# Pool start-up credits, row-halo clearing and end-of-kernel load waits in a fused neighbourhood-attention and three-convolution kernel

A Trainium2 kernel in raw Bass, reviewed for correctness before it was run.

## The reference

~~~python
import numpy as np
import jax
import jax.numpy as jnp
def _softmax(x, axis=-1):
    return jax.nn.softmax(x, axis=axis)
def _gelu(x):
    return jax.nn.gelu(x, approximate=True)
def _silu(x):
    return jax.nn.silu(x)
def _sigmoid(x):
    return jax.nn.sigmoid(x)
def _layernorm(x, axis=-1, eps=1e-5):
    m = jnp.mean(x, axis=axis, keepdims=True)
    v = jnp.var(x, axis=axis, keepdims=True)
    return (x - m) / jnp.sqrt(v + eps)
def _scatter_add(tgt, idx, src, axis=0):
    return tgt.at[idx].add(src)
def _segment_sum(src, seg, n):
    return jax.ops.segment_sum(src, seg, n)
kernel_name = 'mk_conv_seq_d1_conv_nhwc64_566d78'
def setup_inputs(seed: int = 0):
    np.random.seed(seed)
    _w = jnp.asarray
    def _rec_inputs():
        import jax
        import jax.numpy as jnp
        _gk = jax.random.key(seed)
        x = 7.22e-05 + 1 * jax.random.normal(jax.random.fold_in(_gk, 1), (8, 128, 128, 64), jnp.float32)
        return x
    x = _rec_inputs()
    def _L0_conv_setup():
        import jax, jax.numpy as jnp
        import numpy as np
        KR = 3
        def _neighborhood(x):
            B, H, W, C = x.shape
            xp = jnp.pad(x, ((0, 0), (1, 1), (1, 1), (0, 0)))
            views = [xp[:, 1 + i:1 + i + H, 1 + j:1 + j + W, :] for i in (-1, 0, 1) for j in (-1, 0, 1)]
            return jnp.stack(views, axis=3)
        def _conv(x, w, b):
            return jax.lax.conv_general_dilated(x, w, window_strides=(1, 1), padding='SAME', dimension_numbers=('NHWC', 'HWIO', 'NHWC')) + b
        key = jax.random.key(seed)
        ks = jax.random.split(key, 10)
        B, H, W, D = (8, 128, 128, 64)
        g = lambda k, shape, fan: jax.random.normal(k, shape, jnp.float32) * np.float32(1.0 / np.sqrt(fan))
        return {'x': jax.random.normal(ks[0], (B, H, W, D), jnp.float32), 'Q_P': g(ks[1], (D, D), D), 'K_P': g(ks[2], (D, D), D), 'V_P': g(ks[3], (D, D), D), 'ff1_kernel': g(ks[4], (3, 3, D, D), 9 * D), 'ff1_bias': jax.random.normal(ks[5], (D,), jnp.float32) * 0.01, 'ff2_kernel': g(ks[6], (3, 3, D, 2 * D), 9 * D), 'ff2_bias': jax.random.normal(ks[7], (2 * D,), jnp.float32) * 0.01, 'ff3_kernel': g(ks[8], (3, 3, 2 * D, D), 9 * 2 * D), 'ff3_bias': jax.random.normal(ks[9], (D,), jnp.float32) * 0.01}
    _L0_conv_all = _L0_conv_setup()
    _L0_conv_in = {k: v for k, v in _L0_conv_all.items() if k in ('Q_P', 'K_P', 'V_P', 'ff1_kernel', 'ff1_bias', 'ff2_kernel', 'ff2_bias', 'ff3_kernel', 'ff3_bias', )}
    del _L0_conv_all
    return {
        "x": x,
        "L0_conv_Q_P": _L0_conv_in["Q_P"],
        "L0_conv_K_P": _L0_conv_in["K_P"],
        "L0_conv_V_P": _L0_conv_in["V_P"],
        "L0_conv_ff1_kernel": _L0_conv_in["ff1_kernel"],
        "L0_conv_ff1_bias": _L0_conv_in["ff1_bias"],
        "L0_conv_ff2_kernel": _L0_conv_in["ff2_kernel"],
        "L0_conv_ff2_bias": _L0_conv_in["ff2_bias"],
        "L0_conv_ff3_kernel": _L0_conv_in["ff3_kernel"],
        "L0_conv_ff3_bias": _L0_conv_in["ff3_bias"],
    }
def reference(x, L0_conv_Q_P, L0_conv_K_P, L0_conv_V_P, L0_conv_ff1_kernel, L0_conv_ff1_bias, L0_conv_ff2_kernel, L0_conv_ff2_bias, L0_conv_ff3_kernel, L0_conv_ff3_bias):
    import jax
    import jax.numpy as jnp
    def _L0_conv_ref(x, Q_P, K_P, V_P, ff1_kernel, ff1_bias, ff2_kernel, ff2_bias, ff3_kernel, ff3_bias):
        import jax, jax.numpy as jnp
        import numpy as np
        KR = 3
        def _neighborhood(x):
            B, H, W, C = x.shape
            xp = jnp.pad(x, ((0, 0), (1, 1), (1, 1), (0, 0)))
            views = [xp[:, 1 + i:1 + i + H, 1 + j:1 + j + W, :] for i in (-1, 0, 1) for j in (-1, 0, 1)]
            return jnp.stack(views, axis=3)
        def _conv(x, w, b):
            return jax.lax.conv_general_dilated(x, w, window_strides=(1, 1), padding='SAME', dimension_numbers=('NHWC', 'HWIO', 'NHWC')) + b
        B, H, W, D = x.shape
        stk = _neighborhood(x)
        mask = _neighborhood(jnp.ones((B, H, W, 1), x.dtype))
        mask = mask[..., 0]
        q = jnp.einsum('bhwd,de->bhwe', x, Q_P)
        k = jnp.einsum('bhwkd,de->bhwke', stk, K_P)
        v = jnp.einsum('bhwkd,de->bhwke', stk, V_P)
        scores = jnp.einsum('bhwke,bhwe->bhwk', k, q) * mask
        alpha = jax.nn.softmax(scores, axis=-1)
        attn = jnp.einsum('bhwk,bhwke->bhwe', alpha, v)
        t = x + attn
        t_in = t
        t = jax.nn.relu(_conv(t, ff1_kernel, ff1_bias))
        t = jax.nn.relu(_conv(t, ff2_kernel, ff2_bias))
        t = jax.nn.relu(_conv(t, ff3_kernel, ff3_bias))
        return t_in + t
    def _gn(v, G=32, eps=1e-5):
        B_, H_, W_, C_ = v.shape
        g = v.reshape(B_, H_, W_, G, C_ // G)
        m = jnp.mean(g, axis=(1, 2, 4), keepdims=True)
        s = jnp.var(g, axis=(1, 2, 4), keepdims=True)
        return ((g - m) / jnp.sqrt(s + eps)).reshape(v.shape)
    def _ln_c(v, eps=1e-6):
        m = jnp.mean(v, axis=-1, keepdims=True)
        s = jnp.var(v, axis=-1, keepdims=True)
        return (v - m) / jnp.sqrt(s + eps)
    def _ln_t(v, eps=1e-5):
        m = jnp.mean(v, axis=-1, keepdims=True)
        s = jnp.var(v, axis=-1, keepdims=True)
        return (v - m) / jnp.sqrt(s + eps)
    def _to_tokens(v):
        B_, H_, W_, C_ = v.shape
        return v.reshape(B_, H_ * W_, C_)
    def _from_tokens(t, like):
        return t.reshape(like.shape)
    x = _L0_conv_ref(x, L0_conv_Q_P, L0_conv_K_P, L0_conv_V_P, L0_conv_ff1_kernel, L0_conv_ff1_bias, L0_conv_ff2_kernel, L0_conv_ff2_bias, L0_conv_ff3_kernel, L0_conv_ff3_bias)
    return x
_drawn_inputs = setup_inputs
def setup_inputs(seed=0):
    import zlib
    import numpy as np
    out = dict(_drawn_inputs(seed))
    spreads = {}
    factors = {'L0_conv_ff1_bias': 21.716, 'L0_conv_ff2_bias': 8.0, 'L0_conv_ff3_bias': 8.0}
    for name, (base, spread) in spreads.items():
        noise = np.random.default_rng([zlib.crc32(name.encode()), seed]).standard_normal(out[name].shape)
        drawn = base * np.exp(spread * noise) if base else spread * noise
        out[name] = jnp.asarray(drawn.astype(out[name].dtype))
    for name, factor in factors.items():
        out[name] = (out[name] * factor).astype(out[name].dtype)
    return out
~~~

## The kernel before

This version failed with a data race:

~~~text
RaceCondition: Single-core race (core 0)
WRITE(th) without proper synchronization with prior op WRITE(th) which is Pool instruction #5, but this WRITE is only synchronized with Pool instructions through #4.
Prior Instruction I-3324 :  PL Memset wait:S[zeroed]>=1 out=[dt.float32@th_set:[[1300, 128], [1, 130]]] mode=Const constant=0  update:S[t_halo]++1
Current Instruction I-3325 :  PL Memset out=[dt.float32@th_set:[[1300, 128], [1, 130]]] mode=Const constant=0  update:S[u_halo]+=2
~~~

~~~python
from contextlib import ExitStack
import concourse.bass as bass
from concourse import mybir
import numpy as np
F32 = mybir.dt.float32
F32R = mybir.dt.float32r
BF16 = mybir.dt.bfloat16
ALU = mybir.AluOpType
ACT = mybir.ActivationFunctionType
AX_X = mybir.AxisListType.X
IMAGES, H, W, C = 8, 128, 128, 64
PAIRS = IMAGES // 2
BAND = 8
BANDS = H // BAND
STEPS = BANDS + 1
PATCH = 8
HALO = PATCH + 2
KEYS = HALO * HALO
PATCHES = W // PATCH
GROUP = 4
GROUPS = PATCHES // GROUP
HALF = PATCHES // 2
WP = W + 2
RP = BAND // 2
LOADS = PAIRS * BANDS + 3
NEG = -3.0e38
TILES = 8
SPLITS = 6
def build(nc, x_bands, x_keys, qt2, kt, vbd, w1, w2, w3, b1, b2, b3, window, eye, eye16, out):
    with ExitStack() as ctx:
        def sb(name, shape, dt):
            return ctx.enter_context(nc.sbuf_tensor(name, shape, dt))
        def pb(name, shape):
            return ctx.enter_context(nc.psum_tensor(name, shape, F32))
        def sem(name):
            return ctx.enter_context(nc.semaphore(name))
        qt_sb = sb("qt_sb", [C, 128], F32)
        kt_sb = sb("kt_sb", [C, C], F32)
        qk = sb("qk", [128, 128], F32)
        v_sb = sb("v_sb", [128, 128], F32)
        w_raw = [sb(f"w{i + 1}_raw", [128, n, 128], F32) for i, n in enumerate((6, 12, 12))]
        w1h = sb("w1h", [128, 6, 128], F32R)
        w1l = sb("w1l", [128, 6, 128], F32R)
        w2h = sb("w2h", [128, 12, 128], F32R)
        w2l = sb("w2l", [128, 12, 128], F32R)
        w3h = sb("w3h", [128, 12, 128], F32R)
        w3l = sb("w3l", [128, 12, 128], F32R)
        bias = sb("bias", [128, 3], F32)
        window_sb = sb("window_sb", [128, KEYS], BF16)
        eye_sb = sb("eye_sb", [128, 128], F32)
        eye16_sb = sb("eye16_sb", [128, 128], BF16)
        xc = sb("xc", [128, 2, HALO, WP], F32)
        xk = sb("xk", [KEYS, 2, PATCHES, 128], F32)
        rbd = sb("rbd", [128, 2, PATCHES, 2, C], F32)
        negmax = sb("negmax", [128, 2, GROUP], F32)
        expsum = sb("expsum", [128, 2, GROUP], F32)
        expinv = sb("expinv", [128, 2, GROUP], F32)
        prob = sb("prob", [128, 2, GROUP, KEYS], F32)
        probt = sb("probt", [KEYS, 2, GROUP, 128], F32)
        y = sb("y", [128, 2, HALF, C], F32)
        tf = sb("tf", [128, 2, 2, RP + 2, W], F32)
        th = sb("th", [128, 2, RP + 1, WP], F32R)
        tl = sb("tl", [128, 2, RP + 1, WP], F32R)
        zeros = sb("zeros", [128, 4 * WP], F32)
        relu = sb("relu", [128, 2, RP, W], F32)
        uh = sb("uh", [128, 2, RP + 1, WP], F32R)
        ul = sb("ul", [128, 2, RP + 1, WP], F32R)
        vh = sb("vh", [128, 2, BAND + 3, WP], F32R)
        vl = sb("vl", [128, 2, BAND + 3, WP], F32R)
        z = sb("z", [128, 2, RP, W], F32)
        o_sb = sb("o_sb", [128, 2, RP, W], F32)
        conv_bank = [pb(f"conv_bank{i}", [128, RP, W]) for i in range(2)]
        score_bank = [pb(f"score_bank{i}", [128, 512]) for i in range(2)]
        turn_bank = [pb(f"turn_bank{i}", [128, GROUP, 128]) for i in range(2)]
        mix_bank = pb("mix_bank", [128, GROUP, 128])
        proj_bank = pb("proj_bank", [128, HALF, PATCH, PATCH])
        const_in = sem("const_in")
        w_in = [sem(f"w{i}_in") for i in (1, 2, 3)]
        w_high = sem("w_high")
        w_split = sem("w_split")
        zeroed = sem("zeroed")
        qk_done = sem("qk_done")
        qk_ready = sem("qk_ready")
        xc_in = [sem(f"xc{i}_in") for i in range(2)]
        xk_in = [sem(f"xk{i}_in") for i in range(2)]
        proj_done = sem("proj_done")
        r_ready = sem("r_ready")
        scores_done = sem("scores_done")
        max_done = sem("max_done")
        exp_done = sem("exp_done")
        inv_done = sem("inv_done")
        prob_ready = sem("prob_ready")
        turned = sem("turned")
        probt_ready = sem("probt_ready")
        mixed = sem("mixed")
        y_ready = sem("y_ready")
        t_ready = sem("t_ready")
        th_ready = sem("th_ready")
        tl_ready = sem("tl_ready")
        t_halo = sem("t_halo")
        u_halo = sem("u_halo")
        v_halo = sem("v_halo")
        carried = sem("carried")
        tile_done = sem("tile_done")
        tile_read = sem("tile_read")
        low_ready = sem("low_ready")
        o_ready = sem("o_ready")
        sent = [sem(f"sent{i}") for i in range(2)]
        block = ctx.enter_context(nc.Block())
        def schedule(eng, step):
            with eng.Fori(0, PAIRS) as p:
                g0, b0, q0 = p * STEPS, p * BANDS, p * (BANDS // 2)
                step(g0, 0, b0 + 1, q0, 1, True)
                with eng.Fori(0, (BANDS - 2) // 2) as h:
                    for j in range(2):
                        step(g0 + h * 2 + (1 + j), 1 + j, b0 + h * 2 + (2 + j), q0 + h + 1, j, True)
                step(g0 + (BANDS - 1), BANDS - 1, b0 + BANDS, q0 + BANDS // 2, 0, False)
                step(g0 + BANDS, BANDS, b0 + BANDS, q0 + BANDS // 2, 0, True)
        def pairs1(k):
            if k == 0:
                return [(slice(0, 128), 1, RP), (slice(C, 128), 0, 1)]
            return [(slice(0, C), 0, 1)] if k == BANDS else [(slice(0, 128), 0, RP)]
        def pairs2(k):
            return (1, RP) if k == 0 else (0, 1) if k == BANDS else (0, RP)
        def pairs3(k):
            return (2, RP) if k == 0 else (0, 2) if k == BANDS else (0, RP)
        def v_rows(t, i, even, lo, hi):
            first = 4 - even
            return t[:, i, first + 2 * lo:first + 2 * hi - 1:2, 1:1 + W]
        @block.sync
        def _(sp):
            for dst, src in ((qt_sb, qt2), (kt_sb, kt), (v_sb, vbd), (window_sb, window), (eye_sb, eye),
                             (eye16_sb, eye16)):
                sp.dma_start(dst[:], src).then_inc(const_in, 16)
            for i, src in enumerate((b1, b2, b3)):
                sp.dma_start(bias[:, i:i + 1], src).then_inc(const_in, 16)
            def load_xc(b, par):
                sp.dma_start(xc[:, par], x_bands[b]).then_inc(xc_in[par], 16)
            def load_xk(b, par):
                sp.dma_start(xk[:, par], x_keys[b]).then_inc(xk_in[par], 16)
            load_xc(0, 0)
            load_xk(0, 0)
            load_xc(1, 1)
            for i, src in enumerate((w1, w2, w3)):
                sp.dma_start(w_raw[i][:], src).then_inc(w_in[i], 16)
            load_xk(1, 1)
            sp.wait_ge(mixed, GROUPS)
            load_xk(2, 0)
            sp.wait_ge(t_ready, 2)
            load_xc(2, 0)
            def step(G, k, b, q, par, att):
                if att:
                    sp.wait_ge(mixed, b * GROUPS + GROUPS)
                    load_xk(b + 2, par)
                lo, hi = pairs3(k)
                for i in range(2):
                    if att and i == 1:
                        sp.wait_ge(t_ready, b * 2 + 2)
                        load_xc(b + 2, par)
                    sp.wait_ge(o_ready, G * 2 + (i + 1))
                    sp.dma_start(out[i, :, G, lo:hi], o_sb[:, i, lo:hi]).then_inc(sent[i], 16)
            schedule(sp, step)
            for i in range(2):
                sp.wait_ge(sent[i], 16 * PAIRS * STEPS)
        @block.tensor
        def _(pe):
            def proj(weights, moving):
                nc.tensor.matmul(proj_bank[:], weights, moving, start=True, stop=True).then_inc(proj_done, 1)
            def r_product(b, par, half):
                if not isinstance(b, int):
                    pe.wait_ge(t_ready, b * 2 - (1 - half))
                elif b:
                    pe.wait_ge(t_ready, b * 2 - (1 - half))
                elif half:
                    pe.wait_ge(r_ready, 1)
                band = xc[:, par, 1:1 + BAND, 1 + half * 64:65 + half * 64]
                proj(qk[:], band.rearrange("c r (a s) -> c a r s", s=PATCH))
            def v_product(b, half):
                pe.wait_ge(y_ready, b * GROUPS + 2 * (half + 1))
                pe.wait_ge(r_ready, b * 2 + (half + 2))
                proj(v_sb[:], y[:, half])
            def scores(b, par, g):
                pe.wait_ge(r_ready, b * 2 + (g // 2 + 1))
                if not (isinstance(b, int) and g < 2):
                    pe.wait_ge(exp_done, b * GROUPS + (g - 1))
                bank = score_bank[g % 2][:, 0:GROUP * KEYS].rearrange("q (a n) -> q a n", n=KEYS)
                nc.tensor.matmul(bank, eye16_sb[:],
                                 window_sb[:].rearrange("q (o n) -> q o n", o=1).broadcast_to([128, GROUP, KEYS]),
                                 start=True, stop=False)
                for a in range(GROUP):
                    patch = g * GROUP + a
                    last = nc.tensor.matmul(bank[:, a], rbd[:, par, patch],
                                            xc[:, par, :, patch * PATCH:patch * PATCH + HALO],
                                            start=False, stop=a == GROUP - 1)
                last.then_inc(scores_done, 1)
            def turn(b, g):
                pe.wait_ge(prob_ready, b * GROUPS + (g + 1))
                if not (isinstance(b, int) and g < 2):
                    pe.wait_ge(probt_ready, b * GROUPS + (g - 1))
                for a in range(GROUP):
                    last = nc.tensor.transpose(turn_bank[g % 2][0:KEYS, a], prob[:, g % 2, a], eye_sb[:])
                last.then_inc(turned, 1)
            def mix(b, q, par, g):
                if g == 0:
                    pe.wait_ge(xk_in[par], q * 16 + 16)
                pe.wait_ge(probt_ready, b * GROUPS + (g + 1))
                if not (isinstance(b, int) and g == 0):
                    pe.wait_ge(y_ready, b * GROUPS + g)
                for a in range(GROUP):
                    last = nc.tensor.matmul(mix_bank[:, a], xk[:, par, g * GROUP + a], probt[:, g % 2, a],
                                            start=True, stop=True)
                last.then_inc(mixed, 1)
            def accumulate(G, j, products, part=0, of=1):
                lo, hi = products[0][2], products[0][3]
                if part == 0:
                    pe.wait_ge(tile_read, G * TILES + (j + 1))
                n = len(products)
                for i in range(n * part // of, n * (part + 1) // of):
                    weights, moving, _, _ = products[i]
                    last = nc.tensor.matmul(conv_bank[j % 2][:, lo:hi], weights, moving,
                                            start=i == 0, stop=i == n - 1)
                if part == of - 1:
                    last.then_inc(tile_done, 1)
            def passes(taps, wh, wl, xh, xl, lo, hi):
                found = []
                for weights, data in ((wh, xh), (wh, xl), (wl, xh)):
                    for n, rows, col in taps:
                        found.append((weights[:, n], data(rows, col), lo, hi))
                return found
            def conv1(i, lo, hi):
                taps = [(s * 3 + c, s, c) for s in range(2) for c in range(3)]
                at = lambda t: lambda s, c: t[:, i, lo + s:hi + s, c:c + W]
                return passes(taps, w1h, w1l, at(th), at(tl), lo, hi)
            def conv2(i, even, lo, hi):
                taps = [((2 * even + s) * 3 + c, s, c) for s in range(2) for c in range(3)]
                at = lambda t: lambda s, c: t[:, i, lo + s:hi + s, c:c + W]
                return passes(taps, w2h, w2l, at(uh), at(ul), lo, hi)
            def conv3(i, lo, hi):
                taps = [(s * 3 + c, s, c) for s in range(4) for c in range(3)]
                at = lambda t: lambda s, c: t[:, i, 2 * lo + s:2 * hi + s - 1:2, c:c + W]
                return passes(taps, w3h, w3l, at(vh), at(vl), lo, hi)
            pe.wait_ge(const_in, 16 * 9)
            nc.tensor.matmul(score_bank[0][:, 0:C], qt_sb[:], kt_sb[:], start=True, stop=True).then_inc(qk_done, 1)
            pe.wait_ge(qk_ready, 1)
            pe.wait_ge(xc_in[0], 16)
            for half in range(2):
                r_product(0, 0, half)
            scores(0, 0, 0)
            scores(0, 0, 1)
            turn(0, 0)
            scores(0, 0, 2)
            turn(0, 1)
            mix(0, 0, 0, 0)
            scores(0, 0, 3)
            turn(0, 2)
            mix(0, 0, 0, 1)
            v_product(0, 0)
            turn(0, 3)
            mix(0, 0, 0, 2)
            pe.wait_ge(xc_in[1], 16)
            r_product(1, 1, 0)
            mix(0, 0, 0, 3)
            v_product(0, 1)
            r_product(1, 1, 1)
            pe.wait_ge(w_split, 3)
            def step(G, k, b, q, par, att):
                lo, hi = (0, 1) if k == BANDS else (0, RP)
                pe.wait_ge(tl_ready, b * 2)
                pe.wait_ge(t_halo, G + 1)
                accumulate(G, 0, conv1(0, lo, hi))
                if att:
                    scores(b, par, 0)
                accumulate(G, 1, conv1(1, lo, hi))
                if att:
                    scores(b, par, 1)
                    turn(b, 0)
                pe.wait_ge(low_ready, G * SPLITS + 3)
                accumulate(G, 2, conv2(0, 0, *pairs2(k)))
                if att:
                    scores(b, par, 2)
                    turn(b, 1)
                    mix(b, q, par, 0)
                accumulate(G, 3, conv2(0, 1, *pairs2(k)))
                if att:
                    scores(b, par, 3)
                    turn(b, 2)
                    mix(b, q, par, 1)
                pe.wait_ge(low_ready, G * SPLITS + 4)
                accumulate(G, 4, conv2(1, 0, *pairs2(k)))
                if att:
                    v_product(b, 0)
                    turn(b, 3)
                    mix(b, q, par, 2)
                accumulate(G, 5, conv2(1, 1, *pairs2(k)))
                if att:
                    pe.wait_ge(xc_in[1 - par], (q + (1 + par)) * 16)
                    r_product(b + 1, 1 - par, 0)
                    mix(b, q, par, 3)
                pe.wait_ge(low_ready, G * SPLITS + 6)
                accumulate(G, 6, conv3(0, *pairs3(k)))
                if att:
                    v_product(b, 1)
                pe.wait_ge(low_ready, G * SPLITS + 8)
                accumulate(G, 7, conv3(1, *pairs3(k)), 0, 2)
                if att:
                    r_product(b + 1, 1 - par, 1)
                accumulate(G, 7, conv3(1, *pairs3(k)), 1, 2)
            schedule(pe, step)
        @block.scalar
        def _(act):
            def exps(b, g):
                act.wait_ge(max_done, b * GROUPS + (g + 1))
                for a in range(GROUP):
                    last = nc.scalar.activation(prob[:, g % 2, a], score_bank[g % 2][:, a * KEYS:(a + 1) * KEYS],
                                                ACT.Exp, bias=negmax[:, g % 2, a:a + 1],
                                                accum_out=expsum[:, g % 2, a:a + 1])
                last.then_inc(exp_done, 1)
            def keep_y(b, g):
                act.wait_ge(mixed, b * GROUPS + (g + 1))
                half, a = g // 2, (g % 2) * GROUP
                nc.scalar.copy(y[0:C, half, a:a + GROUP], mix_bank[0:C, :, 0:C])
                nc.scalar.copy(y[C:128, half, a:a + GROUP], mix_bank[C:128, :, C:128]).then_inc(y_ready, 1)
            def t_high(G, b, par, half):
                act.wait_ge(t_ready, b * 2 + (half + 1))
                if half == 0 and G is not None:
                    act.wait_ge(t_halo, G + 2)
                nc.scalar.copy(th[:, :, 1:RP + 1, 1 + 64 * half:65 + 64 * half],
                               tf[:, par, :, 2:RP + 2, 64 * half:64 * half + 64]).then_inc(th_ready, 1)
            def relu_twice(G, j, stage, regions, high):
                act.wait_ge(tile_done, G * TILES + (j + 1))
                act.wait_ge(low_ready, G * SPLITS + (j + 1))
                for parts, lo, hi in regions:
                    nc.scalar.activation(relu[parts, j % 2, lo:hi], conv_bank[j % 2][parts, lo:hi], ACT.Relu,
                                         bias=bias[parts, stage:stage + 1])
                for parts, lo, hi in regions:
                    last = nc.scalar.activation(high(parts, lo, hi), conv_bank[j % 2][parts, lo:hi], ACT.Relu,
                                                bias=bias[parts, stage:stage + 1])
                last.then_inc(tile_read, 1)
            def relu_last(G, i, lo, hi):
                act.wait_ge(tile_done, G * TILES + (7 + i))
                nc.scalar.activation(z[:, i, lo:hi], conv_bank[i][:, lo:hi], ACT.Relu,
                                     bias=bias[:, 2:3]).then_inc(tile_read, 1)
            act.wait_ge(const_in, 16 * 9)
            exps(0, 0)
            exps(0, 1)
            exps(0, 2)
            keep_y(0, 0)
            exps(0, 3)
            for g in range(1, 4):
                keep_y(0, g)
            act.wait_ge(zeroed, 1)
            for half in range(2):
                t_high(None, 0, 0, half)
            def step(G, k, b, q, par, att):
                def u(i):
                    act.wait_ge(u_halo, G * 2 + (i + 1))
                    relu_twice(G, i, 0, pairs1(k), lambda parts, lo, hi: uh[parts, i, 1 + lo:1 + hi, 1:1 + W])
                def v(i, even):
                    act.wait_ge(v_halo, G * 2 + (i + 1))
                    relu_twice(G, 2 + 2 * i + even, 1, [(slice(0, 128), *pairs2(k))],
                               lambda parts, lo, hi: v_rows(vh, i, even, lo, hi))
                u(0)
                if att:
                    exps(b, 0)
                u(1)
                if att:
                    exps(b, 1)
                v(0, 0)
                if att:
                    exps(b, 2)
                    keep_y(b, 0)
                v(0, 1)
                if att:
                    exps(b, 3)
                    keep_y(b, 1)
                v(1, 0)
                if att:
                    keep_y(b, 2)
                v(1, 1)
                if att:
                    keep_y(b, 3)
                    t_high(G, b, par, 0)
                relu_last(G, 0, *pairs3(k))
                if att:
                    t_high(G, b, par, 1)
                relu_last(G, 1, *pairs3(k))
            schedule(act, step)
        @block.vector
        def _(dve):
            def keep_r(par, half, use):
                dve.wait_ge(proj_done, use + 1)
                patches = slice(half * HALF, half * HALF + HALF)
                src = proj_bank[:].rearrange("c a r s -> c a (r s)")
                nc.vector.tensor_copy(rbd[0:C, par, patches, 0], src[0:C])
                nc.vector.tensor_copy(rbd[C:128, par, patches, 1], src[C:128]).then_inc(r_ready, 1)
            def max_scores(b, g):
                dve.wait_ge(scores_done, b * GROUPS + (g + 1))
                nc.vector.tensor_reduce(negmax[:, g % 2],
                                        score_bank[g % 2][:, 0:GROUP * KEYS].rearrange("q (a n) -> q a n", n=KEYS),
                                        AX_X, ALU.max, negate=True).then_inc(max_done, 1)
            def norm(b, g):
                dve.wait_ge(exp_done, b * GROUPS + (g + 1))
                nc.vector.reciprocal(expinv[:, g % 2], expsum[:, g % 2]).then_inc(inv_done, 1)
                dve.wait_ge(inv_done, b * GROUPS + (g + 1))
                inv = expinv[:, g % 2].rearrange("q (a o) -> q a o", o=1).broadcast_to([128, GROUP, KEYS])
                nc.vector.tensor_tensor(prob[:, g % 2], prob[:, g % 2], inv, ALU.mult).then_inc(prob_ready, 1)
            def keep_turned(b, g):
                dve.wait_ge(turned, b * GROUPS + (g + 1))
                nc.vector.tensor_copy(probt[:, g % 2], turn_bank[g % 2][0:KEYS]).then_inc(probt_ready, 1)
            def add_x(G, b, par, half, use):
                dve.wait_ge(proj_done, use + 1)
                if half == 0 and G is not None:
                    dve.wait_ge(carried, G + 1)
                for i in range(2):
                    src = slice(i * C, i * C + C)
                    for odd in range(2):
                        o = tf[odd * C:odd * C + C, par, i, 2:RP + 2, 64 * half:64 * half + 64]
                        a = proj_bank[src, :, odd::2, :].rearrange("c a r s -> c r a s")
                        x = xc[src, par, 1 + odd:1 + BAND:2, 1 + 64 * half:65 + 64 * half]
                        last = nc.vector.tensor_tensor(o.rearrange("c r (a s) -> c r a s", s=PATCH), a,
                                                       x.rearrange("c r (a s) -> c r a s", s=PATCH), ALU.add)
                last.then_inc(t_ready, 1)
            def t_low(b, par, half):
                dve.wait_ge(th_ready, b * 2 + (half + 1))
                cols = slice(1 + 64 * half, 65 + 64 * half)
                nc.vector.tensor_tensor(tl[:, :, 1:RP + 1, cols],
                                        tf[:, par, :, 2:RP + 2, 64 * half:64 * half + 64],
                                        th[:, :, 1:RP + 1, cols].bitcast(F32), ALU.subtract).then_inc(tl_ready, 1)
            for t in (th, tl, uh, ul, vh, vl):
                nc.vector.memset(t[:].bitcast(F32), 0.0)
            nc.vector.memset(zeros[:], 0.0)
            nc.vector.memset(tf[:], 0.0)
            nc.vector.memset(rbd[:], 0.0)
            nc.vector.memset(qk[:], 0.0).then_inc(zeroed, 1)
            dve.wait_ge(zeroed, 1)
            dve.wait_ge(qk_done, 1)
            nc.vector.tensor_copy(qk[0:C, 0:C], score_bank[0][0:C, 0:C])
            nc.vector.tensor_copy(qk[C:128, C:128], score_bank[0][C:128, 0:C]).then_inc(qk_ready, 1)
            for half in range(2):
                keep_r(0, half, half)
            def split(i, high, low):
                dve.wait_ge(w_in[i], 16)
                nc.vector.tensor_copy(high[:], w_raw[i][:]).then_inc(w_high, 1)
                dve.wait_ge(w_high, i + 1)
                nc.vector.tensor_tensor(low[:], w_raw[i][:], high[:].bitcast(F32), ALU.subtract).then_inc(w_split, 1)
            max_scores(0, 0)
            max_scores(0, 1)
            norm(0, 0)
            keep_turned(0, 0)
            norm(0, 1)
            max_scores(0, 2)
            keep_turned(0, 1)
            norm(0, 2)
            max_scores(0, 3)
            keep_turned(0, 2)
            norm(0, 3)
            keep_turned(0, 3)
            add_x(None, 0, 0, 0, 2)
            keep_r(1, 0, 3)
            add_x(None, 0, 0, 1, 4)
            keep_r(1, 1, 5)
            for half in range(2):
                t_low(0, 0, half)
            for i, (high, low) in enumerate(((w1h, w1l), (w2h, w2l), (w3h, w3l))):
                split(i, high, low)
            def step(G, k, b, q, par, att):
                def low(j, regions, high_part, low_part):
                    dve.wait_ge(tile_read, G * TILES + (j + 3))
                    for region in regions:
                        parts, lo, hi = region
                        last = nc.vector.tensor_tensor(low_part(*region), relu[parts, j % 2, lo:hi],
                                                       high_part(*region).bitcast(F32), ALU.subtract)
                    last.then_inc(low_ready, 1)
                def u(i):
                    at = lambda t: lambda parts, lo, hi: t[parts, i, 1 + lo:1 + hi, 1:1 + W]
                    low(i, pairs1(k), at(uh), at(ul))
                def v(i, even):
                    at = lambda t: lambda parts, lo, hi: v_rows(t, i, even, lo, hi)
                    low(2 + 2 * i + even, [(slice(0, 128), *pairs2(k))], at(vh), at(vl))
                def finish(i):
                    lo, hi = pairs3(k)
                    dve.wait_ge(tile_read, G * TILES + (9 + i))
                    dve.wait_ge(carried, G + 1)
                    dve.wait_ge(sent[i], G * 16)
                    nc.vector.tensor_tensor(o_sb[:, i, lo:hi], z[:, i, lo:hi], tf[:, k % 2, i, lo:hi],
                                            ALU.add).then_inc(o_ready, 1)
                u(0)
                if att:
                    max_scores(b, 0)
                    norm(b, 0)
                u(1)
                if att:
                    max_scores(b, 1)
                    keep_turned(b, 0)
                    norm(b, 1)
                v(0, 0)
                if att:
                    max_scores(b, 2)
                    keep_turned(b, 1)
                    norm(b, 2)
                v(0, 1)
                if att:
                    max_scores(b, 3)
                    keep_turned(b, 2)
                    norm(b, 3)
                v(1, 0)
                if att:
                    add_x(G, b, par, 0, b * 4 + 2)
                    keep_turned(b, 3)
                v(1, 1)
                if att:
                    keep_r(1 - par, 0, b * 4 + 3)
                    t_low(b, par, 0)
                finish(0)
                if att:
                    add_x(G, b, par, 1, b * 4 + 4)
                    t_low(b, par, 1)
                    keep_r(1 - par, 1, b * 4 + 5)
                finish(1)
            schedule(dve, step)
        @block.gpsimd
        def _(pool):
            def zero(tile):
                return nc.gpsimd.memset(tile.bitcast(F32), 0.0)
            def copy(dst, src):
                none = zeros[:, 0:int(np.prod(dst.shape[1:]))]
                if len(dst.shape) == 3:
                    none = none.rearrange("c (a b) -> c a b", a=dst.shape[1])
                if len(dst.shape) == 4:
                    none = none.rearrange("c (i a b) -> c i a b", i=dst.shape[1], a=dst.shape[2])
                return nc.gpsimd.tensor_tensor(dst, src, none, ALU.add)
            pool.wait_ge(zeroed, 1)
            zero(th[:, 0, 0]).then_inc(t_halo, 1)
            zero(th[:, 0, 0]).then_inc(u_halo, 2)
            zero(th[:, 0, 0]).then_inc(v_halo, 2)
            zero(th[:, 0, 0]).then_inc(tile_read, 2)
            zero(th[:, 0, 0]).then_inc(low_ready, 2)
            def step(G, k, b, q, par, att):
                pool.wait_ge(o_ready, G * 2)
                pool.wait_ge(t_ready, b * 2)
                copy(tf[:, k % 2, :, 0:2], tf[:, 1 - k % 2, :, RP:RP + 2]).then_inc(carried, 1)
                pool.wait_ge(tile_done, G * TILES + 2)
                for t in (th, tl):
                    if k == BANDS:
                        last = copy(t[:, :, 0], zeros[:, 0:2 * WP].rearrange("c (i w) -> c i w", i=2))
                    else:
                        last = copy(t[:, :, 0], t[:, :, RP])
                    if k == BANDS - 1:
                        last = zero(t[:, :, 1])
                last.then_inc(t_halo, 1)
                for i in range(2):
                    pool.wait_ge(tile_done, G * TILES + (4 + 2 * i))
                    for t in (uh, ul):
                        last = copy(t[:, i, 0], t[:, i, RP])
                        if k == BANDS:
                            last = zero(t[0:C, i, 1])
                        if k == BANDS - 1:
                            last = zero(t[C:128, i, 1])
                    last.then_inc(u_halo, 1)
                for i in range(2):
                    pool.wait_ge(tile_done, G * TILES + (7 + i))
                    for t in (vh, vl):
                        last = copy(t[:, i, 0:3], t[:, i, BAND:BAND + 3])
                        if k == BANDS:
                            last = zero(t[:, i, 4])
                        if k == BANDS - 1:
                            last = zero(t[:, i, 5])
                    last.then_inc(v_halo, 1)
            schedule(pool, step)
def kernel(**inputs):
    import concourse.bacc as bacc
    from concourse.bass_utils import run_bass_kernel_spmd
    given = {n.removeprefix("L0_conv_"): np.asarray(a) for n, a in inputs.items()}
    f32 = np.float32
    padded = np.zeros((PAIRS, 2, H + 2, WP, C), f32)
    padded[:, :, 1:-1, 1:-1] = given["x"].reshape(2, PAIRS, H, W, C).swapaxes(0, 1)
    x_bands = np.zeros((LOADS, 128, HALO, WP), f32)
    x_keys = np.zeros((LOADS, HALO, HALO, PATCHES, 2, C), f32)
    for n in range(PAIRS * BANDS):
        p, row = n // BANDS, n % BANDS * BAND
        band = padded[p, :, row:row + HALO]
        x_bands[n] = band.transpose(0, 3, 1, 2).reshape(128, HALO, WP)
        for a in range(PATCHES):
            x_keys[n, :, :, a] = band[:, :, a * PATCH:a * PATCH + HALO].transpose(1, 2, 0, 3)
    vbd = np.zeros((128, 128), f32)
    vbd[:C, :C] = vbd[C:, C:] = given["V_P"]
    k1, k2, k3 = (given[f"ff{i}_kernel"] for i in (1, 2, 3))
    w1 = np.zeros((128, 2, 3, 128), f32)
    w2 = np.zeros((128, 4, 3, 128), f32)
    w3 = np.zeros((128, 4, 3, 128), f32)
    for c in range(3):
        for s in range(2):
            for i in range(2):
                for o in range(2):
                    tap = 2 * s + i - o
                    if 0 <= tap < 3:
                        w1[i * C:i * C + C, s, c, o * C:o * C + C] = k1[tap, c]
        for even in range(2):
            for s in range(2):
                for i in range(2):
                    tap = 2 * s + i - (0 if even else 1)
                    if 0 <= tap < 3:
                        w2[i * C:i * C + C, 2 * even + s, c] = k2[tap, c]
        for s in range(4):
            for o in range(2):
                if 0 <= s - o < 3:
                    w3[:, s, c, o * C:o * C + C] = k3[s - o, c]
    window = np.full((2, PATCH, PATCH, HALO, HALO), NEG, f32)
    for r in range(PATCH):
        for c in range(PATCH):
            window[:, r, c, r:r + 3, c:c + 3] = 0.0
    bf16 = mybir.dt.np(BF16)
    data = {
        "x_bands": x_bands,
        "x_keys": x_keys.reshape(LOADS, KEYS, PATCHES, 128),
        "qt2": np.concatenate([given["Q_P"].T, given["Q_P"].T], axis=1),
        "kt": given["K_P"].T,
        "vbd": vbd,
        "w1": w1.reshape(128, 6, 128),
        "w2": w2.reshape(128, 12, 128),
        "w3": w3.reshape(128, 12, 128),
        "b1": np.concatenate([given["ff1_bias"]] * 2).reshape(128, 1),
        "b2": given["ff2_bias"].reshape(128, 1),
        "b3": np.concatenate([given["ff3_bias"]] * 2).reshape(128, 1),
        "window": window.reshape(128, KEYS).astype(bf16),
        "eye": np.eye(128, dtype=f32),
        "eye16": np.eye(128, dtype=f32).astype(bf16),
    }
    nc = bacc.Bacc("TRN2", target_bir_lowering=False, num_devices=1)
    arrays, args = {}, []
    for name, a in data.items():
        arrays[name] = np.ascontiguousarray(a)
        args.append(nc.dram_tensor(name, a.shape, mybir.dt.from_np(a.dtype), kind="ExternalInput").ap())
    out = nc.dram_tensor("out", (2, 128, PAIRS * STEPS, RP, W), F32, kind="ExternalOutput").ap()
    build(nc, *args, out)
    got = run_bass_kernel_spmd(nc, [arrays], core_ids=[0]).results[0]["out"]
    got = got.reshape(2, 2, C, PAIRS, STEPS * RP, W)[:, :, :, :, 2:2 + H // 2]
    return np.ascontiguousarray(got.transpose(0, 3, 4, 1, 5, 2)).reshape(IMAGES, H, W, C)
~~~

## The change

The kernel streams eight-row bands through local attention and three chained 3x3 convolutions, with five engines ordered by hand-written semaphores. This version hands out Pool's initial semaphore credits from memsets on separate columns of a small scratch tile, so that no two start-up instructions write the same bytes. It also clears the whole `u` halo row at both ends of an image, and it makes the sync engine wait for the trailing prefetch loads before the block ends.

~~~diff
--- before.py
+++ after.py
@@ -61,8 +61,9 @@
         tf = sb("tf", [128, 2, 2, RP + 2, W], F32)
         th = sb("th", [128, 2, RP + 1, WP], F32R)
         tl = sb("tl", [128, 2, RP + 1, WP], F32R)
         zeros = sb("zeros", [128, 4 * WP], F32)
+        credits = sb("credits", [128, 5], F32)
         relu = sb("relu", [128, 2, RP, W], F32)
         uh = sb("uh", [128, 2, RP + 1, WP], F32R)
         ul = sb("ul", [128, 2, RP + 1, WP], F32R)
         vh = sb("vh", [128, 2, BAND + 3, WP], F32R)
@@ -161,8 +162,10 @@
                     sp.dma_start(out[i, :, G, lo:hi], o_sb[:, i, lo:hi]).then_inc(sent[i], 16)
             schedule(sp, step)
             for i in range(2):
                 sp.wait_ge(sent[i], 16 * PAIRS * STEPS)
+                sp.wait_ge(xc_in[i], 16 * ((LOADS + 1 - i) // 2))
+                sp.wait_ge(xk_in[i], 16 * ((LOADS + 1 - i) // 2))
         @block.tensor
         def _(pe):
             def proj(weights, moving):
                 nc.tensor.matmul(proj_bank[:], weights, moving, start=True, stop=True).then_inc(proj_done, 1)
@@ -529,13 +532,11 @@
                 if len(dst.shape) == 4:
                     none = none.rearrange("c (i a b) -> c i a b", i=dst.shape[1], a=dst.shape[2])
                 return nc.gpsimd.tensor_tensor(dst, src, none, ALU.add)
             pool.wait_ge(zeroed, 1)
-            zero(th[:, 0, 0]).then_inc(t_halo, 1)
-            zero(th[:, 0, 0]).then_inc(u_halo, 2)
-            zero(th[:, 0, 0]).then_inc(v_halo, 2)
-            zero(th[:, 0, 0]).then_inc(tile_read, 2)
-            zero(th[:, 0, 0]).then_inc(low_ready, 2)
+            for i, (credit, n) in enumerate(((t_halo, 1), (u_halo, 2), (v_halo, 2), (tile_read, 2),
+                                             (low_ready, 2))):
+                zero(credits[:, i:i + 1]).then_inc(credit, n)
             def step(G, k, b, q, par, att):
                 pool.wait_ge(o_ready, G * 2)
                 pool.wait_ge(t_ready, b * 2)
                 copy(tf[:, k % 2, :, 0:2], tf[:, 1 - k % 2, :, RP:RP + 2]).then_inc(carried, 1)
@@ -551,12 +552,10 @@
                 for i in range(2):
                     pool.wait_ge(tile_done, G * TILES + (4 + 2 * i))
                     for t in (uh, ul):
                         last = copy(t[:, i, 0], t[:, i, RP])
-                        if k == BANDS:
-                            last = zero(t[0:C, i, 1])
-                        if k == BANDS - 1:
-                            last = zero(t[C:128, i, 1])
+                        if k >= BANDS - 1:
+                            last = zero(t[:, i, 1])
                     last.then_inc(u_halo, 1)
                 for i in range(2):
                     pool.wait_ge(tile_done, G * TILES + (7 + i))
                     for t in (vh, vl):
~~~

## The check

The check is the build for the chip, then a run in the instruction-level simulator with its race detector on. The run must end, and the outputs must be finite and agree with the reference within bounds. The ways it can end:

A. it passes
B. a data race: two accesses to the same memory (SBUF, PSUM or DRAM) that nothing orders, a PSUM bank conflict among them
C. a semaphore race: a wait that different increments can meet, or an increment or clear that is not ordered with a wait and can change what the wait sees
D. deadlock or hang: instructions wait on each other for ever, whether the build finds the cycle, the simulator stops, or the run times out
E. NaN or inf turns up in an output or on the way
F. wrong values: finite, but they differ from the reference by more than the check allows
G. a read of memory that was never written or still holds another tile's data, or an access out of bounds
H. the build refuses the kernel: no space, an operand or instruction that the hardware rules do not allow, or a check of the builder such as low-precision accumulation
I. the chip stops the program with an error

## The review, before the run

**Start-up credits.** The old race was five Pool memsets on the same `th[:, 0, 0]`. Now `zero(credits[:, i:i + 1])` writes five disjoint 4-byte columns that nobody reads. Each credit keeps its value (1, 2, 2, 2, 2), and `pool.wait_ge(zeroed, 1)` still precedes them.

`tile_read` and `low_ready` each have two incrementing engines, so order matters.
- PE waits `tile_read` >= 1, which only Pool can meet. ACT's first increment follows PE's `tile_done`.
- ACT waits `low_ready` >= 1 before the `tile_read` increment that DVE's first `low_ready` increment follows.

Both pairs are ordered.

**Halo row of `u`.** `if k >= BANDS - 1: last = zero(t[:, i, 1])` now clears all 128 partitions.
- After k=15, the next step writes only `uh[0:C, i, 1]`, so the upper half must be zero, and it is.
- After k=16, step 0 writes `C:128` of that row and the lower half must be zero, and it is.
- Pool writes after `tile_done` G*8+4+2i, so conv2 of that image is finished. ACT's next write waits `u_halo` 2G+i+1, exactly the previous step's increment.
- Row 1 overlaps neither row 0 nor row RP=4, so the Pool pair needs no wait between them.

**Final load waits.** LOADS is 67. Bands 0, 1 and 2 are loaded up front. The 64 attention steps, b=1..64, load b+2 = 3..66. That gives 34 even and 33 odd loads, matching `(LOADS + 1 - i) // 2`. All four waits can be met.

**Pool against itself across trips.** In the old run Pool's program order did not satisfy the detector, so each repeated write here needs a chain of waits or an explicit drain.
- `tf` carry: `o_ready` 2G follows `finish`, which waited `carried`.
- `th`/`tl` row 0: `t_halo` to PE to `tile_done`.
- `uh`/`vh`: the halo semaphore to ACT, `tile_read`, DVE, `low_ready`, PE, `tile_done`.

**DVE against itself.** `expinv` has `inv_done`. Start-up memsets have the `zeroed` wait. `finish` reading `tf` after `add_x` is covered by `carried`, since Pool waited `t_ready` 2b. `o_sb` reuse waits `sent`.

**Step k=16, the odd one.** Attention fills `tf[:, 0, :, 2:6]` while `finish` reads rows 0:2 of the same parity, so they are disjoint. `t_high` waits `t_halo` G+2, after conv1 and Pool's zero row. Safe.

**PSUM.** Eight full banks are used.
- `proj_bank` alternates r and v products. v(b,0) waits `r_ready` 2b+2 and v(b,1) waits 2b+3; r(b+1,half) waits `t_ready` 2b+1+half. DVE's use numbers 4b+2..4b+5 match.
- `conv_bank`: tile j needs tile j-2 read, and 2+(j-1)=j+1 is the wait.
- `score_bank` is freed by `exp_done`, `turn_bank` by `probt_ready`, `mix_bank` by `y_ready`.
- The interleaved r product inside conv3 uses another bank. The start flag clears written-bits per bank, as the Trainium skill's "PSUM — Partial Sum Buffer" page says, so the open conv group is untouched.

**Buffers in flight.** `xc[par]` reloads after `t_ready` 2b+2, beyond every PE and DVE read of that band. `xk[par]` reloads after all four mixes. Each `xc_in` and `xk_in` semaphore has one transfer outstanding.

**Deadlock.** Walking the prologue and one attention step through PE, ACT, DVE, Pool and SP, every wait is met by an earlier instruction of its producer. There are eight `tile_read` and six `low_ready` increments per step, including k=15 without attention.

**Values and initialisation.** Conv row mapping checks: u pair r holds rows 2r-1 and 2r, v index is row+5, and output pair r is pair r-2. Host slice `2:2 + H // 2` drops the unwritten DRAM rows. Bands 64..66 are zeros, giving finite softmax. Out-of-image keys score 0, as in the reference. The three float32r passes keep the convolutions near fp32 precision.

**Space.** About 174 KB per partition is used, below the usable limit. The new memset form is ordinary.

Least trust: the long transitive orderings around k=15, k=16 and the next k=0, because the old run stopped at Pool's second memset and shows nothing about them.

Chances: A 0.75, B 0.10, C 0.02, D 0.03, E 0.03, F 0.04, G 0.01, H 0.01, I 0.01.
Forecast: A.

## The result

The version passed the check.

## Why

**Start-up credits.** The earlier run decides this place. It stopped where a Pool memset of `th` followed another on the same bytes: "this WRITE is only synchronized with Pool instructions through #4". Program order on one engine was not enough for the race detector. The new line `zero(credits[:, i:i + 1]).then_inc(credit, n)` gives each credit its own 4-byte column. No two of these writes overlap, and no other line touches the tile. Moving all five to one shared column would bring the same overlap back.

Row 0 of image 0 in `th` loses its start-up zeroing by Pool but keeps DVE's: `for t in (th, tl, uh, ul, vh, vl):` memsets the whole tile. The first convolution reads that row only after `pe.wait_ge(tl_ready, b * 2)`, and DVE issues the instructions behind that count after its memsets.

The amounts stay 1, 2, 2, 2, 2, and the waits need them. PE waits for `G * TILES + (j + 1)` on `tile_read`. Tile j needs the bank of tile j-2, which is `G * TILES + (j - 1)` reads, plus the 2 credits. ACT waits for `G * SPLITS + (j + 1)` on `low_ready` with the same offset. With one `tile_read` credit too few, PE's second tile would wait for ACT's read of the first tile, although it uses the other bank.

**The `u` halo row.** Row 1 holds pair 0 of the next step. After k = 15, `zero(t[:, i, 1])` clears both halves. Step 16 then writes only `uh[0:C, i, 1]`, so the upper half, image row 128, stays zero. After k = 16 the row is cleared again. The next k = 0 writes only `C:128` of it, so the lower half, row -1, stays zero.

Before the clear, `pool.wait_ge(tile_done, G * TILES + (4 + 2 * i))` means both conv2 tiles of that image are finished. After it, ACT's next write waits for `G * 2 + (i + 1)` on `u_halo`, which includes this step's increment. Clearing only the lower half at k = 15 would leave an old row as row 128 and give wrong values.

Row 0 is left stale after k = 16. That does no harm, because `pairs2(0)` is `(1, RP)`, so conv2 starts reading at row 1.

**Final waits.** Three bands are loaded up front and 64 attention steps load b + 2, so bands 0 to 66 make 67 loads: 34 of parity 0 and 33 of parity 1. `16 * ((LOADS + 1 - i) // 2)` gives 544 and 528. Using 34 for both would hang SP. The waits cover what no consumer waits for: band 66 in `xc[0]` and `xk[0]`, and band 65 in `xk[1]`.

**Repeated buffers.** `z` and `relu` are rewritten only after DVE has read them, through ACT's `low_ready` waits. ACT's wait in `v(0, 0)` counts DVE's first `low` of the step, which stands after both `finish` calls of the step before. `th` is protected by `act.wait_ge(t_halo, G + 2)`.

**Not settled.** Three changes were made together and only the combined result is shown. The earlier run proves that the overlapping credit writes could not stay as they were, with no wait between them. Whether the old split clear of the `u` row, or the missing final waits, would have failed is not run.

## On a chip

The shown check is a build and a simulator run; nothing shown ran on a chip, so hardware timing and the accuracy of the three-pass float32r products there stay open. By the code, each PSUM bank has one accessor at a time, ordered by semaphores. That matters because the Trainium skill's "PSUM — Partial Sum Buffer" says two engines on the same bank and quadrant at once raise an error instead of stalling.

## The review in hindsight

The forecast was right. The deciding step was to carry the detector's treatment of one engine's own writes, seen in the earlier failure, over the whole kernel: five disjoint columns for the credits, then a chain of semaphores for each tile that Pool rewrites on every trip. The counts of 34 and 33 loads and the walk through k = 15, k = 16 and the next k = 0 closed the other two changes with numbers.

There is one real gap. The old credits also zeroed `th[:, 0, 0]`, which the first convolution reads. The review says the new columns are read by nobody, but does not say what still clears that row. The answer is DVE's memset loop over `(th, tl, uh, ul, vh, vl)`, ordered for PE through `tl_ready`. A smaller one is row 0 of `uh`, which stays stale after k = 16; the review does not note that `pairs2(0)` starts at 1 and skips it.

## What to carry to other kernels

When an instruction exists only to carry a semaphore increment, check what it writes: this race detector reported two such Pool writes to the same bytes, with no wait on the first one's completion between them, as a race. When its target moves to scratch, find what else initialises the old target and what orders that with its first reader. When an end-of-kernel wait is added for prefetches, count the loads per semaphore, including those nobody consumes, since a count too high never ends.
